# A change to a kernel

A Trainium2 kernel in raw Bass. Each change is traced through the code before it is run; then its result is given, and at the end why.

## The inputs

From the reference program:

~~~python
kernel_name = 'mk_macaron_d1_jaxref_r4_aebc8a'
_drawn_inputs = setup_inputs
def setup_inputs(seed: int=0):
    np.random.seed(seed)
    _w = jnp.asarray
    def _L0_attn_setup():
        import jax, jax.numpy as jnp
        import numpy as np
        NUM_HEADS = 16
        LN_EPS = 1e-05
        FEAT_EPS = 0.0001
        key = jax.random.key(seed)
        ks = jax.random.split(key, 4)
        B, L, D = (2, 512, 256)
        scale = 0.02
        return {'x': jax.random.normal(ks[0], (B, L, D), dtype=jnp.float32), 'Wqkv': jax.random.normal(ks[1], (3 * D, D), dtype=jnp.float32) * scale, 'bqkv': jnp.zeros((3 * D,), dtype=jnp.float32), 'Wout': jax.random.normal(ks[2], (D, D), dtype=jnp.float32) * scale, 'bout': jnp.zeros((D,), dtype=jnp.float32), 'gamma': jnp.ones((D,), dtype=jnp.float32), 'beta': jnp.zeros((D,), dtype=jnp.float32)}
    _L0_attn_in = _L0_attn_setup()
    def _L0_ffn_setup():
        import jax, jax.numpy as jnp
        import numpy as np
        BLOCK = 16
        _GRID = jnp.array([0.0, 0.5, 1.0, 1.5, 2.0, 3.0, 4.0, 6.0], dtype=jnp.float32)
        _MID = jnp.array([0.25, 0.75, 1.25, 1.75, 2.5, 3.5, 5.0], dtype=jnp.float32)
        def fp4_quant_dequant(x):
            shape = x.shape
            xb = x.reshape(shape[:-1] + (shape[-1] // BLOCK, BLOCK))
            scale = jnp.max(jnp.abs(xb), axis=-1, keepdims=True) / 6.0
            scale = jnp.maximum(scale, jnp.float32(1e-12))
            xn = xb / scale
            idx = jnp.searchsorted(_MID, jnp.abs(xn))
            q = _GRID[idx] * jnp.sign(xn) * scale
            return q.reshape(shape)
        def fp4_linear(x, w):
            xq = fp4_quant_dequant(x)
            wq = fp4_quant_dequant(w)
            return jnp.einsum('bsk,nk->bsn', xq, wq)
        key = jax.random.key(seed)
        k1, k2, k3, k4 = jax.random.split(key, 4)
        H, I = (256, 704)
        x = jax.random.normal(k1, (4, 1024, H), dtype=jnp.float32)
        w_gate = jax.random.normal(k2, (I, H), dtype=jnp.float32) * 0.02
        w_up = jax.random.normal(k3, (I, H), dtype=jnp.float32) * 0.02
        w_down = jax.random.normal(k4, (H, I), dtype=jnp.float32) * 0.02
        return {'x': x, 'w_gate': w_gate, 'w_up': w_up, 'w_down': w_down}
    _L0_ffn_in = _L0_ffn_setup()
    _d = {'L0_attn_x': _L0_attn_in['x'], 'L0_attn_Wqkv': _L0_attn_in['Wqkv'], 'L0_attn_bqkv': _L0_attn_in['bqkv'], 'L0_attn_Wout': _L0_attn_in['Wout'], 'L0_attn_bout': _L0_attn_in['bout'], 'L0_attn_gamma': _L0_attn_in['gamma'], 'L0_attn_beta': _L0_attn_in['beta'], 'L0_ffn_w_gate': _L0_ffn_in['w_gate'], 'L0_ffn_w_up': _L0_ffn_in['w_up'], 'L0_ffn_w_down': _L0_ffn_in['w_down']}
    _x0 = _d['L0_attn_x']
    _d['L0_attn_x'] = jax.random.normal(jax.random.fold_in(jax.random.key(seed), 1), (16, 1024, 256), dtype=_x0.dtype)
    del _x0
    return _d
def setup_inputs(seed=0):
    import zlib
    import numpy as np
    out = dict(_drawn_inputs(seed))
    spreads = {'L0_attn_bqkv': (0.0, 0.1),
     'L0_attn_bout': (0.0, 0.1),
     'L0_attn_gamma': (1.0, 0.2),
     'L0_attn_beta': (0.0, 0.1)}
    factors = {'L0_ffn_w_gate': 3.281, 'L0_ffn_w_up': 3.259, 'L0_ffn_w_down': 3.286}
    for name, (base, spread) in spreads.items():
        noise = np.random.default_rng([zlib.crc32(name.encode()), seed]).standard_normal(out[name].shape)
        drawn = base * np.exp(spread * noise) if base else spread * noise
        out[name] = jnp.asarray(drawn.astype(out[name].dtype))
    for name, factor in factors.items():
        out[name] = (out[name] * factor).astype(out[name].dtype)
    return out
~~~

## The kernel

This version passes the check below. Parts that the changes do not touch are left out, as marked.

~~~python
from contextlib import ExitStack
from dataclasses import dataclass
from typing import Callable
import math
import concourse.bass as bass
from concourse import mybir
F32 = mybir.dt.float32
F16 = mybir.dt.float16
BF16 = mybir.dt.bfloat16
I16 = mybir.dt.int16
I32 = mybir.dt.int32
ALU = mybir.AluOpType
ACT = mybir.ActivationFunctionType
AXX = mybir.AxisListType.X
RMAX = bass.bass_isa.ReduceOp.max
P = 128
D = 256
DC = D // P
INNER = 704
SUB = P // 2
BLK = 16
XB = D // BLK
HB = INNER // BLK
HEADS, E = 16, 16
# ... lines 25 to 27 left out
EXP_MASK = 0x7F800000
# ... lines 29 to 32 left out
HL = 2 * INNER
HLC = HL // P
HIC = -(-INNER // P)
# ... lines 36 to 44 left out
TURN = 8
ATTN_TURN = 4
def in_order(eng, step, first, end):
    for i in range(first, end):
        step(eng, i, i % 2)
def in_turns(eng, step, first, end, turn):
# ... lines 51 to 65 stand in the diff
    in_order(eng, attn, attn_end, N + ahead - 7)
    for k in range(7):
        attn(eng, N + ahead - 7 + k, (N + ahead - 7 + k) % 2)
# ... lines 69 to 75 stand in the diff
    CH = L // P
    x_t = x.rearrange("b (c p) d -> (b c) p d", p=P)
    out_t = out.rearrange("b (c p) d -> (b c) p d", p=P)
    with ExitStack() as whole:
        def sem(name):
            return whole.enter_context(nc.semaphore(name))
        def sbuf(name, shape, dt=F32, scope=whole):
            return scope.enter_context(nc.sbuf_tensor(name, shape, dt))
# ... lines 84 to 86 left out
        wd_hi = sbuf("wd_hi", [P, HLC, D], F16)
        wd_lo = sbuf("wd_lo", [P, HIC, D], F16)
        unscale = sbuf("unscale", [P, 4])
        ident = sbuf("ident", [P, P])
# ... lines 91 to 95 left out
        A = attention_constants(sbuf, N)
        area = (nc.sbuf_base + 31) // 32 * 32
        sbuf("stage_area", [P, (nc.sbuf_usable_end - nc.sbuf_base) // 4 - 16])
        def at(name, offset, shape, dt=F32):
            return nc.alloc_sbuf_tensor_at(name, shape, dt, offset=area + offset)
        x_loaded, stored = sem("x_loaded"), sem("stored")
        attn_added = sem("attn_added")
        ffn_sems = {n: sem("ffn_" + n) for n in FFN_SEMS}
# ... lines 104 to 110 stand in the diff
        block = whole.enter_context(nc.Block())
# ... lines 112 to 201 stand in the diff
    sync: Callable = None
    vector: Callable = None
    gpsimd: Callable = None
    scalar: Callable = None
    tensor: Callable = None
@dataclass
class FfnWeights:
# ... lines 209 to 216 stand in the diff
    lower: Callable
# ... lines 218 to 234 stand in the diff
    bias: Callable
    turn: Callable
    turned: Callable
def prepare_ffn(nc, sem, scratch, wg, wu, wd, wgu_hi, wgu_lo, wd_hi, wd_lo, unscale, ident, ident16, minus_half, eps, minus_one, offsets):
    COLS = DC * INNER
# ... lines 240 to 245 stand in the diff
        def sb(shape, dt=F32):
            nonlocal taken
            cols = math.prod(shape[1:]) * (1 if dt == F32 else 0.5)
            first, taken = taken, taken + -(-int(cols) // 8) * 8
            part = scratch[0:shape[0], first:first + int(cols)]
            return part if dt == F32 else part.bitcast(dt)
        raw = [sb([P, COLS]) for _ in names]
        scale, inv = [[sb([P, NB]) for _ in names] for _ in range(2)]
        quarter = [sb([P, COLS], I16) for _ in names]
        odd, q = [[sb([P, COLS], F16) for _ in names] for _ in range(2)]
# ... lines 256 to 267 stand in the diff
        def load_gate_up(sp):
            for w, src in zip(GATE_UP, (wg, wu)):
                for kc in range(DC):
                    sp.dma_start(raw[w][kc * SUB:(kc + 1) * SUB].rearrange("p (t k) -> p t k", t=RT),
                                 src[:, kc * P:(kc + 1) * P].rearrange("(t p) k -> p t k", p=SUB)).then_inc(loaded[w], 16)
        def load_down(sp):
            sp.dma_start(raw[DOWN].rearrange("p (t k) -> p t k", t=DC), wd.rearrange("(t p) k -> p t k", p=P)).then_inc(loaded[DOWN], 16)
# ... lines 275 to 280 stand in the diff
            nc.gpsimd.memset(minus_one[:], -1.0).then_inc(zeroed, 1)
            nc.gpsimd.memset(offsets[:, 0:1], 0.5).then_inc(zeroed, 1)
            nc.gpsimd.memset(offsets[:, 1:2], -HALF_MIN / 8.0).then_inc(zeroed, 1)
            pool.wait_ge(ident_done, 2)
# ... lines 285 to 294 stand in the diff
            n_step += 1
            ins.then_inc(step, 1)
        def then(dve, ins):
# ... lines 298 to 314 stand in the diff
                then(dve, nc.vector.tensor_scalar(unscale[:, at], pow2[:, at], 1.0 / WS, 0.5 * HALF_MIN, ALU.mult, ALU.mult))
            else:
                then(dve, nc.vector.tensor_scalar(unscale[:, at], pow2[:, at], 1.0 / WS, None, ALU.mult))
        def values(dve, w):
            dve.wait_ge(odd_ready, w + 1)
            mark(nc.vector.tensor_scalar(q[w].bitcast(I16), odd[w].bitcast(I16), TO_CODE, TO_CODE, ALU.add, ALU.subtract))
            then(dve, nc.vector.tensor_scalar(scale[w], scale[w], up2[:, w:w + 1], None, ALU.mult))
            nc.vector.tensor_tensor(blocks(raw[w]), blocks(q[w]), over_block(scale[w], NB), ALU.mult).then_inc(val_ready, 1)
        def by_chunk(w):
            return raw[w].rearrange("p (c h) -> p c h", c=DC) if w == DOWN else raw[w]
        def upper(act, w):
            act.wait_ge(val_ready, w + 1)
            if w == DOWN:
                nc.scalar.activation(hi_down[:, :, 0:INNER], by_chunk(w), ACT.Copy)
                nc.scalar.activation(hi_down[:, :, INNER:], by_chunk(w)[:, :, 0:SUB], ACT.Copy).then_inc(hi_ready, 1)
            else:
                nc.scalar.activation(hi[w], raw[w], ACT.Copy).then_inc(hi_ready, 1)
        def lower(dve, w):
            dve.wait_ge(val_ready, w + 1)
            dve.wait_ge(hi_ready, w + 1)
            if w == DOWN:
                nc.vector.tensor_tensor(lo_down[:, :, 0:INNER], by_chunk(w), hi_down[:, :, 0:INNER], ALU.subtract).then_inc(lo_ready, 1)
            else:
                nc.vector.tensor_tensor(lo[w], raw[w], hi[w], ALU.subtract).then_inc(lo_ready, 1)
        sets = ([], [])
        for w in GATE_UP:
            for n, dst in ((0, wgu_hi), (1, wgu_lo)):
                for a, b in ((0, RT // 2 + 1), (RT // 2 + 1, RT)):
# ... lines 343 to 355 stand in the diff
        def turn_sets(pe, n, first, end):
            for s in range(first, end):
                part, src, _ = sets[n][s]
                pe.wait_ge((hi_ready, lo_ready)[n], part)
                if s >= 2:
                    pe.wait_ge(copied[n], s - 1)
# ... lines 362 to 388 stand in the diff
                nc.scalar.activation(sets[0][s][2], from_bank(0, s), ACT.Copy).then_inc(hi_copied, 1)
        def copies_lo(dve, first, end):
            for s in range(first, end):
                dve.wait_ge(lo_turned, s + 1)
                nc.vector.tensor_copy(sets[1][s][2], from_bank(1, s)).then_inc(lo_copied, 1)
# ... lines 394 to 400 stand in the diff
X_AHEAD = 4
W = INNER + D
def ffn_places(**first):
    places, at = {}, 45696
    for name, size in (("h_unscale", 512), ("neg_mean", 4), ("var", 4), ("rstd", 4), ("shift", 4), ("scale", 4 * (W // BLK)), ("h_scale_hi", 2 * HB), ("h_scale_lo", 4 * HB), ("h_top", 4), ("h_pow2", 4), ("h_rpow2", 4)):
# ... lines 406 to 415 left out
def ffn(nc, S, T, at, N, half, x_sb, x_t, out_t, wgu_hi, wgu_lo, wd_hi, wd_lo, unscale, minus_half, eps, minus_one, offsets,
        x_loaded, attn_added, stored):
    base, round_base = half * N, half * (N + X_AHEAD)
    with ExitStack() as scope:
        place = FFN_PLACES[half]
        def sb(name, shape, dt=F32):
            return at(f"ffn{half}_{name}", place[name], shape, dt)
        def pair(name, shape, dt=F32):
            return [at(f"ffn{half}_{name}{j}", place[name][j], shape, dt) for j in range(2)]
        def psum(name, shape, dt=F32):
            return scope.enter_context(nc.psum_tensor(f"ffn{half}_{name}", shape, dt))
# ... lines 427 to 445 left out
        if half == 0:
            ps_gu = [psum(f"ps_gu{j}", [P, 3 * 512]) for j in range(2)]
            ps_down = psum("ps_down", [P, 512])
            per_block = psum("per_block", [P, 2, 256])
        else:
            per_block = psum("per_block", [P, 2, 256])
            ps_gu = [psum(f"ps_gu{j}", [P, 3 * 512]) for j in range(2)]
            ps_down = psum("ps_down", [P, 512])
        amax, inv = per_block[:, 0, 0:W // BLK], per_block[:, 1, 0:W // BLK]
        def ready(eng, name, t, k=1, per=1):
            eng.wait_ge(S[name], (t + base) * per + k)
        def freed(eng, name, t, bufs, per=1):
# ... lines 458 to 460 left out
        def turned(eng, name, t, par):
# ... lines 462 to 471 left out
        def in_round(r):
            if not valid(r, N) and not valid(r + X_AHEAD, N):
                return None
            return slice(0 if valid(r, N) else INNER, W if valid(r + X_AHEAD, N) else INNER)
        def blocks_in(cols):
            return slice(cols.start // BLK, cols.stop // BLK)
        def load(sp, t):
            if not (isinstance(t, int) and t == 0):
                sp.wait_ge(x_loaded, t * 16)
# ... lines 481 to 487 stand in the diff
            if valid(tx, N):
                ready(sp, "x_split", tx)
                sp.sem_inc(S["turn"], 1)
                freed(sp, "up_done", tx, 2)
                sp.sem_inc(S["turn"], 1)
                sp.dma_start_transpose(xT[par][:], x_hl[par][:]).then_inc(S["xT" + even_odd], 16)
            if valid(th, N):
                ready(sp, "h_split", th)
                sp.sem_inc(S["turn"], 1)
                freed(sp, "down_done", th, 2)
                sp.sem_inc(S["turn"], 1)
                sp.dma_start_transpose(hT[par][:], h_hl[par][:]).then_inc(S["hT" + even_odd], 16)
            if half == 1 and valid(to, N):
                ready(sp, "added", to)
                sp.sem_inc(S["turn"], 1)
                sp.dma_start(out_t[to], x_sb[:, to, :]).then_inc(stored, 16)
        def vector_step(dve, i, par):
            oth = 1 - par
            th, tx, ta = i, i + X_AHEAD, i - 4
            front, back = in_round(i), in_round(i - 1)
            if valid(th, N):
                ready(dve, "up_done", th)
                ready(dve, "silu", th)
                nc.vector.scalar_tensor_tensor(hx[par][:, 0:INNER], ps_gu[par][:, INNER:2 * INNER], unscale[:, 1:2], silu[:], ALU.mult, ALU.mult).then_inc(S["h"], 1)
# ... lines 512 to 517 left out
            if front:
# ... lines 519 to 521 left out
                at = blocks_in(front)
# ... lines 523 to 559 left out
        def gpsimd_step(pool, i, par):
            th, tx, ts = i - 2, i + 2, i + 5
# ... lines 562 to 661 left out
PAIRS = P // (2 * E)
VW = E + 1
# ... lines 664 to 685 left out
    def sb(name, shape, dt=F32):
        return sbuf("attn_" + name, shape, dt)
# ... lines 688 to 696 left out
def attention(nc, S, at, N, x_sb, A, ident, minus_half, eps, F, attn_added, set_up):
    unscale, o_scale, one, rows, causal, diag, even, odd, of_pair, of_pair_eps, eps2, own, ones3, bout3, feat_eps, keep = (
        A.unscale, A.o_scale, A.one, A.rows, A.causal, A.diag, A.even, A.odd, A.of_pair, A.of_pair_eps, A.eps2, A.own, A.ones3, A.bout3, A.feat_eps, A.keep)
    with ExitStack() as scope:
        def sb(name, shape, dt=F32):
            return at("attn_" + name, ATTN_PLACES[name], shape, dt)
        def pair(name, shape, dt=F32):
            return [at(f"attn_{name}{j}", ATTN_PLACES[name][j], shape, dt) for j in range(2)]
        def psum(name, shape, dt=F32):
            return scope.enter_context(nc.psum_tensor("attn_" + name, shape, dt))
# ... lines 707 to 721 left out
        first, second = sb("first", [P, DC, PAIRS, VW]), sb("second", [P, DC, PAIRS, VW])
        mid = pair("mid", [P, DC, PAIRS, VW])
        before = pair("before", [P, DC, PAIRS, VW])
# ... lines 725 to 736 left out
        def ready(eng, name, t, k=1, per=1):
            eng.wait_ge(S[name], t * per + k)
        def freed(eng, name, t, bufs, per=1):
# ... lines 740 to 760 left out
        def turned(eng, name, t, par):
# ... lines 762 to 765 left out
        def sync_step(sp, i, par):
            tx, tv, to, oth = i + 3, i + 1, i - 1, 1 - par
# ... lines 768 to 770 left out
                sp.sem_inc(S["turn"], 1)
                freed(sp, "num_done", tv, 2)
                sp.sem_inc(S["turn"], 1)
# ... lines 774 to 778 left out
                sp.sem_inc(S["turn"], 1)
                freed(sp, "proj_done", to, 2)
                sp.sem_inc(S["turn"], 1)
# ... lines 782 to 784 left out
                sp.sem_inc(S["turn"], 1)
                freed(sp, "v_done", tx, 2)
                sp.sem_inc(S["turn"], 1)
# ... lines 788 to 825 left out
                nc.vector.scalar_tensor_tensor(by_head(before[par][:]), by_head(mid[oth][:]), column(keep, i), by_head(second[:]), ALU.mult, ALU.add).then_inc(S["before"], 1)
# ... lines 827 to 853 left out
        def gpsimd_step(pool, i, par):
            oth = 1 - par
            tn, tx, tm, to, tb, tz = i + 3, i + 2, i - 1, i - 2, i - 3, i - 3
# ... lines 857 to 873 left out
                pool.sem_inc(S["turn"], 1)
# ... lines 875 to 903 left out
                pool.sem_inc(S["turn"], 1)
# ... lines 905 to 907 left out
        def scalar_step(act, i, par):
            oth = 1 - par
            tn, tf, to = i + 3, i + 1, i - 2
# ... lines 911 to 956 left out
        def tensor_step(pe, i, par):
            oth = 1 - par
            tf, tn, to = i + 1, i - 1, i - 2
# ... lines 960 to 1020 left out
            if valid(i, N):
                ready(pe, "k_nat", i)
                pe.sem_inc(S["turn"], 1)
# ... lines 1024 to 1026 left out
                pe.sem_inc(S["turn"], 1)
# ... lines 1028 to 1035 left out
            if valid(to, N):
                turned(pe, "oT", to, par)
                freed(pe, "z_gamma", to, 1)
                nc.tensor.matmul(ps_z[:, 0:D], ones3[:], bout3[:], start=True, stop=False)
                terms = three_terms(oT[par])
                for n, (aT, w, k) in enumerate(terms):
                    last = nc.tensor.matmul(ps_z[:, 0:D].rearrange("p (t m) -> p t m", t=DC), aT, w[:, QT:, k], start=False, stop=(n == len(terms) - 1))
# ... lines 1043 to 1049 stand in the diff
        nonlocal taken
        cols = math.prod(shape[1:]) * (1 if dt == F32 else 0.5)
        first, taken = taken, taken + -(-int(cols) // 8) * 8
        part = scratch[0:shape[0], first:first + int(cols)]
# ... lines 1054 to 1067 stand in the diff
    zero_rows, centred, with_bias = sem("attn_zero_rows"), sem("attn_w_centred"), sem("attn_w_with_bias")
    causal_ready, pair_ready = sem("attn_causal"), sem("attn_pairs")
    LOADS = 5 + 2 * DC + 2 * (HEADS // 2)
    parts = (slice(0, QT * D), slice(QT * D, (QT + DC) * D))
    def load(sp):
        sp.dma_start(raw[:, 0:2 * DC, :], wqkv[0:2 * D].rearrange("(t p) k -> p t k", p=P)).then_inc(loaded, 16)
        for n in range(DC):
            for g in range(2):
# ... lines 1076 to 1085 stand in the diff
        sp.wait_ge(split, 2)
        part, dst = ((hi, A.w_hi), (lo, A.w_lo))[k % 2]
        n = (QT + DC) // 2
        at = slice(k // 2 * n, (k // 2 + 1) * n)
        sp.dma_start_transpose(dst[:, at].rearrange("p t c m -> p (t c) m"), part[:, at.start * D:at.stop * D]).then_inc(S["w_turned"], 16)
    def turned(sp):
        sp.wait_ge(S["w_turned"], 64)
    def gpsimd(pool):
        nc.gpsimd.memset(causal_all, 1.0).then_inc(filled, 1)
        nc.gpsimd.memset(diag[:], 1.0).then_inc(filled, 1)
        nc.gpsimd.memset(keep[:], 1.0).then_inc(filled, 1)
        nc.gpsimd.memset(A.feat_eps[:], FEAT_EPS).then_inc(done, 1)
        nc.gpsimd.memset(A.ones3[:], 1.0).then_inc(done, 1)
        nc.gpsimd.memset(bout3[:], 0.0).then_inc(zero_rows, 1)
        nc.gpsimd.memset(A.one[:], 1.0).then_inc(done, 1)
        nc.gpsimd.memset(eps2[:, 0:1], LN_EPS).then_inc(done, 1)
        pool.wait_ge(filled, 3)
        nc.gpsimd.affine_select(out=causal_all, in_=causal_all, compare_op=ALU.is_ge, fill=0.0, base=0,
# ... lines 1104 to 1107 left out
        nc.gpsimd.affine_select(out=diag[:], in_=diag[:], compare_op=ALU.is_ge, fill=0.0, base=E - 1,
                                pattern=[[0, DC], [E, 2 * PAIRS]], channel_multiplier=-1).then_inc(diag_ready, 1)
        nc.gpsimd.memset(keep[:].rearrange("p (b c) -> p b c", c=CH)[:, :, 0:1], 0.0).then_inc(done, 1)
    def masks(act):
        act.wait_ge(causal_ready, 1)
        for a in range(2):
            at = slice(a * SUB, (a + 1) * SUB)
            nc.scalar.activation(A.causal[at], causal_all[at, at], ACT.Copy).then_inc(done, 1)
    def centre(pool):
# ... lines 1117 to 1121 left out
    n_step = 0
    def mark(ins):
        nonlocal n_step
        n_step += 1
        ins.then_inc(step, 1)
    def then(dve, ins):
        mark(ins)
        dve.wait_ge(step, n_step)
    def tops(dve):
        dve.wait_ge(diag_ready, 1)
        nc.vector.tensor_reduce(A.even[:], diag[:].rearrange("p c (j a) -> p c a j", a=2)[:, 0, 0, :], AXX, ALU.max).then_inc(even_ready, 1)
        nc.vector.tensor_reduce(in_pair, diag[:, 0, :].rearrange("p (j a) -> p j a", a=2), AXX, ALU.max).then_inc(pair_ready, 1)
        nc.vector.tensor_tensor(A.own[:], diag[:, :, 0:PAIRS], diag[:, :, PAIRS:], ALU.add).then_inc(done, 1)
        dve.wait_ge(with_bias, 2)
        for w, at in enumerate(parts):
            last = nc.vector.tensor_reduce(top[:, w:w + 1], raw_all[:, at], AXX, ALU.max, apply_absolute_value=True)
        last.then_inc(top_ready, 1)
        dve.wait_ge(even_ready, 1)
        nc.vector.tensor_scalar(A.odd[:], A.even[:], -1.0, 1.0, ALU.mult, ALU.add).then_inc(done, 1)
# ... lines 1141 to 1155 stand in the diff
        mark(nc.vector.tensor_scalar(o_down, o_down, 1.0 / WS, None, ALU.mult))
        nc.vector.tensor_scalar(unscale[:, 0:1], pow2[:, 0:1], 1.0 / WS, None, ALU.mult).then_inc(done, 1)
        nc.vector.tensor_scalar(unscale[:, 1:2], pow2[:, 0:1], -1.0 / WS, None, ALU.mult).then_inc(done, 1)
        nc.vector.tensor_scalar(o_scale[:, 0:1], o_up, WS, None, ALU.mult).then_inc(done, 1)
        dve.wait_ge(step, n_step)
        nc.vector.tensor_copy(o_scale[:, 2:3], o_down).then_inc(done, 1)
        then(dve, nc.vector.tensor_scalar(o_scale[:, 1:2], pow2[:, 1:2], 1.0 / WS, o_down, ALU.mult, ALU.mult))
        then(dve, nc.vector.reciprocal(z_up, o_scale[:, 1:2]))
    def upper(act):
        act.wait_ge(scaled, 1)
        for w, at in enumerate(parts):
            nc.scalar.activation(hi[:, at], raw_all[:, at], ACT.Copy, scale=up2[:, w:w + 1]).then_inc(hi_ready, 1)
    def lower(dve):
        dve.wait_ge(scaled, 1)
        for w, at in enumerate(parts):
            dve.wait_ge(hi_ready, w + 1)
            nc.vector.scalar_tensor_tensor(lo[:, at], raw_all[:, at], up2[:, w:w + 1], hi[:, at], ALU.mult, ALU.subtract).then_inc(split, 1)
    def bias_rows(dve):
        dve.wait_ge(zero_rows, 1)
        mark(nc.vector.tensor_scalar(eps2[:, 1:2], z_up, LN_EPS, z_up, ALU.mult, ALU.mult))
        then(dve, nc.vector.tensor_scalar(spare, rows[0:3, 0, :], z_up[0:3], None, ALU.mult))
        for k in range(2):
            then(dve, nc.vector.tensor_copy(part3[k], spare))
            then(dve, nc.vector.tensor_tensor(spare, spare, part3[k], ALU.subtract))
# ... lines 1180 to 1186 stand in the diff
    import numpy as _np
    import concourse.bacc as _bacc
    from concourse import mybir as _mybir
    from concourse.bass_utils import run_bass_kernel_spmd as _run
    nc = _bacc.Bacc("TRN2", target_bir_lowering=False, num_devices=1)
    arrays, args = {}, []
    for name in _INS:
        a = _np.ascontiguousarray(inputs[name])
        arrays[f"in_{name}"] = a
        args.append(nc.dram_tensor(f"in_{name}", a.shape, _mybir.dt.from_np(a.dtype), kind="ExternalInput").ap())
    shape = arrays["in_L0_attn_x"].shape
    args.append(nc.dram_tensor("out", shape, _mybir.dt.float32, kind="ExternalOutput").ap())
# ... lines 1199 to 1201 left out
~~~

## The check

Each version is built for the chip and then run in the instruction-level simulator with its race detector on. The run must end, and the outputs must be finite and agree with the reference within bounds. A version can fail by a data race, a semaphore race, a deadlock, NaN or inf, wrong values, a read of memory that it has not written, or a refusal by the build. The simulator fills memory that was never written with NaN and refuses most reads of bytes that still belong to an earlier tile.

## Change 1, to the kernel above

~~~diff
--- before.py
+++ after.py
@@ -51,15 +51,15 @@
     with eng.Fori(first, end - turn + 1, turn) as i:
         for k in range(turn):
             step(eng, i + k, (first + k) % 2)
-FIRST = 6
+FIRST, DEPTH = 12, 6
 def stages(eng, N, ffn_0, attn, ffn_1, ffn_ahead=6):
     first, ahead = FIRST, 4
     def loop_end(n_ahead, begin, turn):
         return begin + (N - n_ahead - begin) // turn * turn
     in_turns(eng, ffn_0, first, loop_end(ffn_ahead, first, TURN), TURN)
-    in_order(eng, ffn_0, loop_end(ffn_ahead, first, TURN), N + first - 2 * ahead)
+    in_order(eng, ffn_0, loop_end(ffn_ahead, first, TURN), N + DEPTH - 2 * ahead)
     for k in range(2 * ahead):
-        ffn_0(eng, N + first - 2 * ahead + k, k % 2)
+        ffn_0(eng, N + DEPTH - 2 * ahead + k, k % 2)
         attn(eng, k - ahead, k % 2)
     attn_end = loop_end(ahead, ahead, ATTN_TURN)
     in_turns(eng, attn, ahead, attn_end, ATTN_TURN)
@@ -69,7 +69,7 @@
         ffn_1(eng, k - 6, k % 2)
     in_order(eng, ffn_1, 1, first)
     in_turns(eng, ffn_1, first, loop_end(6, first, TURN), TURN)
-    in_order(eng, ffn_1, loop_end(6, first, TURN), N + first)
+    in_order(eng, ffn_1, loop_end(6, first, TURN), N + DEPTH)
 def macaron(nc, x, wqkv, bqkv, wout, bout, gamma, beta, wg, wu, wd, out):
     B, L, _ = x.shape
     N = B * L // P
@@ -104,7 +104,7 @@
         attn_sems = {n: sem("attn_" + n) for n in ATTN_SEMS}
         scratch = x_sb[:].rearrange("p n d -> p (n d)")
         of_ffn = prepare_ffn(nc, sem, scratch[:, 38 * D:], wg, wu, wd, wgu_hi, wgu_lo, wd_hi, wd_lo, unscale, ident, ident16, minus_half, eps, minus_one, offsets)
-        of_attn = prepare_attention(nc, sem, attn_sems, scratch[:, 105 * D:], CH, wqkv, bqkv, wout, bout, gamma, beta, ident, A)
+        of_attn = prepare_attention(nc, sem, attn_sems, scratch[:, 105 * D:], CH, wqkv, bqkv, wout, bout, gamma, beta, ident, of_ffn.top, of_ffn.all_powers_at, A)
         of_ffn_0, of_ffn_1 = [ffn(nc, ffn_sems, attn_sems, at, N, half, x_sb, x_t, out_t, wgu_hi, wgu_lo, wd_hi, wd_lo, unscale,
                                   minus_half, eps, minus_one, offsets, x_loaded, attn_added, stored) for half in range(2)]
         of_attn_steps = attention(nc, attn_sems, at, N, x_sb, A, ident, minus_half, eps, ffn_sems, attn_added, sem("attn_set_up"))
@@ -112,90 +112,106 @@
         @block.sync
         def _(sp):
             ffn_step = of_ffn_0.sync
+            in_order(sp, ffn_step, -9, -8)
             of_ffn.load_gate_up(sp)
-            ffn_step(sp, -14, 0)
+            in_order(sp, ffn_step, -8, -7)
             of_ffn.load_down(sp)
+            in_order(sp, ffn_step, -7, -6)
             of_attn.load(sp)
-            in_order(sp, ffn_step, -13, 2)
+            in_order(sp, ffn_step, -6, -5)
+            of_attn.load_v(sp, 0, 4)
+            in_order(sp, ffn_step, -5, -4)
+            of_attn.load_v(sp, 4, 8)
+            in_order(sp, ffn_step, -4, -3)
+            of_attn.load_rows(sp)
+            in_order(sp, ffn_step, -3, 1)
+            of_ffn.turn_hi(sp)
+            in_order(sp, ffn_step, 1, 2)
+            of_ffn.turn_lo(sp)
+            in_order(sp, ffn_step, 2, 8)
             for k in range(4):
                 of_attn.turn(sp, k)
-                ffn_step(sp, 2 + k, k % 2)
+                ffn_step(sp, 8 + k, k % 2)
             of_ffn.drained(sp)
             of_attn.turned(sp)
-            stages(sp, N, ffn_step, of_attn_steps.sync, of_ffn_1.sync, 14)
+            stages(sp, N, ffn_step, of_attn_steps.sync, of_ffn_1.sync, 9)
             sp.wait_ge(stored, 16 * N)
         @block.vector
         def _(dve):
             ffn_step = of_ffn_0.vector
             of_ffn.scales(dve, 0)
             of_ffn.scales(dve, 1)
+            of_ffn.tops(dve, 0)
             of_ffn.powers(dve, 0, 2)
+            in_order(dve, ffn_step, -6, -3)
             of_ffn.values(dve, 0)
+            of_ffn.values(dve, 1)
+            in_order(dve, ffn_step, -3, -2)
+            of_ffn.lower(dve, 0)
+            of_ffn.lower(dve, 1)
+            of_ffn.copies_lo(dve, 0, 4)
+            in_order(dve, ffn_step, -2, -1)
             of_ffn.scales(dve, 2)
-            of_ffn.lower(dve, 0)
-            of_ffn.values(dve, 1)
-            of_ffn.powers(dve, 2, 3)
-            of_ffn.copies_lo(dve, 0, 2)
-            in_order(dve, ffn_step, -6, -3)
-            of_ffn.lower(dve, 1)
-            of_ffn.values(dve, 2)
-            of_ffn.copies_lo(dve, 2, 4)
-            in_order(dve, ffn_step, -3, -2)
-            of_ffn.lower(dve, 2)
-            in_order(dve, ffn_step, -2, -1)
-            of_ffn.copies_lo(dve, 4, 6)
             of_attn.tops(dve)
             in_order(dve, ffn_step, -1, 0)
+            of_ffn.tops(dve, 1)
+            of_ffn.powers(dve, 2, 3)
+            of_attn.take_powers(dve)
+            in_order(dve, ffn_step, 0, 1)
+            of_ffn.values(dve, 2)
+            in_order(dve, ffn_step, 1, 2)
+            of_ffn.lower(dve, 2)
+            in_order(dve, ffn_step, 2, 3)
             of_attn.powers(dve)
-            in_order(dve, ffn_step, 0, 1)
+            in_order(dve, ffn_step, 3, 5)
             of_attn.lower(dve)
-            in_order(dve, ffn_step, 1, 2)
+            in_order(dve, ffn_step, 5, 7)
             of_attn.bias(dve)
-            in_order(dve, ffn_step, 2, FIRST)
+            in_order(dve, ffn_step, 7, FIRST)
             stages(dve, N, ffn_step, of_attn_steps.vector, of_ffn_1.vector)
         @block.gpsimd
         def _(pool):
             ffn_step = of_ffn_0.gpsimd
             of_ffn.gpsimd(pool)
             of_attn.gpsimd(pool)
-            of_ffn.reduce(pool, 0)
-            of_ffn.reduce(pool, 1)
-            of_ffn.reduce(pool, 2)
-            in_order(pool, ffn_step, -6, -3)
+            in_order(pool, ffn_step, -6, -1)
             of_attn.centre(pool)
-            in_order(pool, ffn_step, -3, -1)
-            of_attn.reduce(pool)
             in_order(pool, ffn_step, -1, FIRST)
             stages(pool, N, ffn_step, of_attn_steps.gpsimd, of_ffn_1.gpsimd)
         @block.scalar
         def _(act):
             ffn_step = of_ffn_0.scalar
             of_attn.masks(act)
+            in_order(act, ffn_step, -6, -5)
             of_ffn.rounds(act, 0)
+            in_order(act, ffn_step, -5, -4)
             of_ffn.rounds(act, 1)
+            in_order(act, ffn_step, -4, -2)
             of_ffn.upper(act, 0)
-            in_order(act, ffn_step, -6, -5)
+            of_ffn.upper(act, 1)
+            of_ffn.copies_hi(act, 0, 4)
+            in_order(act, ffn_step, -2, 0)
             of_ffn.rounds(act, 2)
-            in_order(act, ffn_step, -5, -4)
-            of_ffn.upper(act, 1)
-            of_ffn.copies_hi(act, 0, 2)
-            in_order(act, ffn_step, -4, -3)
-            of_ffn.copies_hi(act, 2, 4)
-            in_order(act, ffn_step, -3, -2)
+            in_order(act, ffn_step, 0, 1)
             of_ffn.upper(act, 2)
-            in_order(act, ffn_step, -2, -1)
-            of_ffn.copies_hi(act, 4, 8)
-            in_order(act, ffn_step, -1, 1)
+            in_order(act, ffn_step, 1, 4)
             of_attn.upper(act)
-            in_order(act, ffn_step, 1, FIRST)
+            in_order(act, ffn_step, 4, FIRST)
             stages(act, N, ffn_step, of_attn_steps.scalar, of_ffn_1.scalar)
         @block.tensor
         def _(pe):
             ffn_step = of_ffn_0.tensor
+            of_ffn.turn_tops(pe, 0)
+            of_ffn.all_powers(pe, 0)
             of_ffn.tensor_gate_up(pe)
             in_order(pe, ffn_step, -6, 1)
-            of_ffn.tensor_down(pe)
-            in_order(pe, ffn_step, 1, FIRST)
+            of_attn.tops_made(pe)
+            of_ffn.turn_tops(pe, 1)
+            of_ffn.all_powers(pe, 1)
+            in_order(pe, ffn_step, 1, 4)
+            of_ffn.down_turned(pe)
+            in_order(pe, ffn_step, 4, 5)
+            in_order(pe, ffn_step, 5, FIRST)
             stages(pe, N, ffn_step, of_attn_steps.tensor, of_ffn_1.tensor)
 @dataclass
 class Programs:
@@ -209,8 +225,8 @@
     load_gate_up: Callable
     load_down: Callable
     gpsimd: Callable
-    reduce: Callable
     scales: Callable
+    tops: Callable
     powers: Callable
     values: Callable
     upper: Callable
@@ -218,17 +234,26 @@
     rounds: Callable
     copies_hi: Callable
     copies_lo: Callable
+    turn_tops: Callable
+    all_powers: Callable
     tensor_gate_up: Callable
-    tensor_down: Callable
+    turn_hi: Callable
+    turn_lo: Callable
+    down_turned: Callable
     drained: Callable
+    top: object
+    all_powers_at: object
 @dataclass
 class AttentionWeights:
     load: Callable
+    load_v: Callable
+    load_rows: Callable
     gpsimd: Callable
     masks: Callable
     centre: Callable
     tops: Callable
-    reduce: Callable
+    tops_made: Callable
+    take_powers: Callable
     powers: Callable
     upper: Callable
     lower: Callable
@@ -240,6 +265,7 @@
     NB = COLS // BLK
     RT = INNER // SUB
     GATE_UP, DOWN = (0, 1), 2
+    PREPARED = 9
     with ExitStack() as scope:
         names = ("gate", "up", "down")
         taken = 0
@@ -256,12 +282,18 @@
         hi, lo = [[sb([P, COLS], F16) for _ in GATE_UP] for _ in range(2)]
         hi_down = sb([P, DC * (INNER + SUB)], F16).rearrange("p (c h) -> p c h", c=DC)
         lo_down = sb([P, DC * HIC * P], F16).rearrange("p (c h) -> p c h", c=DC)
-        top, gtop, pow2, up2 = [sb([P, 4]) for _ in range(4)]
-        scope.enter_context(nc.psum_tensor("ps_first_tile", [P, 3, 512]))
+        top = [sb([P, P]) for _ in range(2)]
+        diag = [sb([P, 4], BF16) for _ in range(2)]
+        ones = sb([P, P], BF16)
+        gtop = sb([P, 2])
+        pow2, up2 = [sb([P, 4]) for _ in range(2)]
+        first_tile = scope.enter_context(nc.psum_tensor("ps_first_tile", [P, 3, 512]))
         ps = scope.enter_context(nc.psum_tensor("ps_prep", [P, 4, 1024], F16))
+        ps_tops = [(bank[:, 0:P], bank[:, P:P + 4]) for bank in (first_tile[:, 0], ps[:, 3].bitcast(F32))]
         loaded = [sem(f"w_loaded_{n}") for n in names]
         zeroed, ident_done = sem("prep_zeroed"), sem("ident_done")
-        step, top_ready, gtop_ready = sem("prep_step"), sem("prep_top"), sem("prep_gtop")
+        step, top_ready, top_turned = sem("prep_step"), sem("prep_top"), sem("prep_top_turned")
+        diag_ready, pow_ready, turned = sem("prep_diag"), sem("prep_pow"), sem("prep_down_turned")
         y_ready, quarter_ready, odd_ready = sem("prep_y"), sem("prep_quarter"), sem("prep_odd")
         val_ready, hi_ready, lo_ready = sem("prep_val"), sem("prep_hi"), sem("prep_lo")
         hi_turned, lo_turned, hi_copied, lo_copied = sem("prep_hi_turned"), sem("prep_lo_turned"), sem("prep_hi_copied"), sem("prep_lo_copied")
@@ -275,6 +307,9 @@
         def gpsimd(pool):
             nc.gpsimd.memset(ident[:], 0.0).then_inc(ident_done, 1)
             nc.gpsimd.memset(ident16[:], 0.0).then_inc(ident_done, 1)
+            nc.gpsimd.memset(top[0], 0.0).then_inc(zeroed, 1)
+            nc.gpsimd.memset(top[1], 0.0).then_inc(zeroed, 1)
+            nc.gpsimd.memset(ones, 1.0).then_inc(zeroed, 1)
             nc.gpsimd.memset(lo_down[:, :, INNER:], 0.0).then_inc(zeroed, 1)
             nc.gpsimd.memset(minus_half[:], -0.5).then_inc(zeroed, 1)
             nc.gpsimd.memset(eps[:], LN_EPS).then_inc(zeroed, 1)
@@ -285,10 +320,7 @@
             for m in (ident, ident16):
                 nc.gpsimd.affine_select(out=m[:], in_=m[:], compare_op=ALU.not_equal, fill=1.0, base=0,
                                         pattern=[[-1, P]], channel_multiplier=1).then_inc(ident_done, 1)
-            pool.wait_ge(zeroed, 6)
-        def reduce(pool, w):
-            pool.wait_ge(top_ready, w + 1)
-            nc.gpsimd.partition_all_reduce(gtop[:, w:w + 1], top[:, w:w + 1], P, RMAX).then_inc(gtop_ready, 1)
+            pool.wait_ge(zeroed, PREPARED)
         n_step = 0
         def mark(ins):
             nonlocal n_step
@@ -298,17 +330,26 @@
             mark(ins)
             dve.wait_ge(step, n_step)
         def scales(dve, w):
+            if w == 0:
+                dve.wait_ge(zeroed, PREPARED)
+                dve.wait_ge(ident_done, 4)
             dve.wait_ge(loaded[w], 16 if w == DOWN else 16 * DC)
             then(dve, nc.vector.tensor_reduce(inv[w], blocks(raw[w]), AXX, ALU.max, apply_absolute_value=True))
-            nc.vector.tensor_reduce(top[:, w:w + 1], inv[w], AXX, ALU.max).then_inc(top_ready, 1)
+            nc.vector.tensor_reduce(top[w // DOWN][:, w:w + 1], inv[w], AXX, ALU.max).then_inc(top_ready, 1)
             then(dve, nc.vector.tensor_scalar(scale[w], inv[w], 1.0 / (6.0 * HALF_MIN), MIN_SCALE / HALF_MIN, ALU.mult, ALU.max))
             then(dve, nc.vector.reciprocal(inv[w], scale[w]))
             nc.vector.tensor_tensor(blocks(raw[w]), blocks(raw[w]), over_block(inv[w], NB), ALU.mult).then_inc(y_ready, 1)
+        def tops(dve, n):
+            dve.wait_ge(top_turned, n + 1)
+            most = gtop[:, n:n + 1]
+            then(dve, nc.vector.tensor_reduce(most, ps_tops[n][0], AXX, ALU.max))
+            then(dve, nc.vector.tensor_scalar(most, most, 1e-30, None, ALU.max))
+            then(dve, nc.vector.tensor_scalar(most.bitcast(I32), most.bitcast(I32), EXP_MASK, None, ALU.bitwise_and))
+            nc.vector.tensor_scalar(diag[n], ident[:, 0:4], most, None, ALU.mult).then_inc(diag_ready, 1)
         def powers(dve, first, end):
             at = slice(first, end)
-            dve.wait_ge(gtop_ready, end)
-            then(dve, nc.vector.tensor_scalar(pow2[:, at], gtop[:, at], 1e-30, None, ALU.max))
-            then(dve, nc.vector.tensor_scalar(pow2[:, at].bitcast(I32), pow2[:, at].bitcast(I32), EXP_MASK, None, ALU.bitwise_and))
+            dve.wait_ge(pow_ready, first // DOWN + 1)
+            then(dve, nc.vector.tensor_copy(pow2[:, at], ps_tops[first // DOWN][1][:, at]))
             then(dve, nc.vector.reciprocal(up2[:, at], pow2[:, at]))
             mark(nc.vector.tensor_scalar(up2[:, at], up2[:, at], WS, None, ALU.mult))
             if first == DOWN:
@@ -343,13 +384,6 @@
                     src = [(hi, lo)[n][w][:, t * P:(t + 1) * P] for t in range(a, b)]
                     at = slice(w * INNER + a * SUB, w * INNER + b * SUB)
                     sets[n].append((w + 1, src, dst[:, :, at].rearrange("p c (t j) -> p c t j", j=SUB)))
-        for n, part, dst, nch in ((0, hi_down, wd_hi, HLC), (1, lo_down, wd_lo, HIC)):
-            for c in range(0, nch, 3):
-                m = min(3, nch - c)
-                begin = [(c + j) * P if n == 1 or (c + j) * P < INNER else (c + j) * P - INNER for j in range(m)]
-                src = [part[:, t, b:b + P] for b in begin for t in range(DC)]
-                sets[n].append((DOWN + 1, src, dst[:, c:c + m, :].rearrange("p c n -> p (c n)")))
-        GU_SETS = 2 * len(GATE_UP)
         copied = (hi_copied, lo_copied)
         def bank(n, s):
             return ps[:, 2 * n + s % 2]
@@ -362,27 +396,41 @@
                 for j, a in enumerate(src):
                     last = nc.tensor.transpose(bank(n, s)[:, j * P:(j + 1) * P], a, ident16[:])
                 last.then_inc((hi_turned, lo_turned)[n], 1)
+        def turn_tops(pe, n):
+            if n == 0:
+                pe.wait_ge(ident_done, 4)
+            pe.wait_ge(top_ready, DOWN + n)
+            nc.tensor.transpose(ps_tops[n][0], top[n], ident[:]).then_inc(top_turned, 1)
+        def all_powers(pe, n):
+            pe.wait_ge(diag_ready, n + 1)
+            nc.tensor.matmul(ps_tops[n][1], ones, diag[n], start=True, stop=True).then_inc(pow_ready, 1)
         def tensor_gate_up(pe):
-            pe.wait_ge(ident_done, 4)
             for w in GATE_UP:
                 for n in range(2):
                     turn_sets(pe, n, 2 * w, 2 * w + 2)
-            for n in range(2):
-                pe.wait_ge(copied[n], GU_SETS)
-        def tensor_down(pe):
-            for n in range(2):
-                turn_sets(pe, n, GU_SETS, len(sets[n]))
             drained(pe)
+        def turn_hi(sp):
+            sp.wait_ge(hi_ready, DOWN + 1)
+            for t in range(DC):
+                at = slice(t * P, (t + 1) * P)
+                sp.dma_start_transpose(wd_hi[:, 0:HIC, at], hi_down[:, t, :]).then_inc(turned, 16)
+                sp.dma_start_transpose(wd_hi[:, HIC:HLC, at], hi_down[:, t, SUB:INNER]).then_inc(turned, 16)
+        def turn_lo(sp):
+            sp.wait_ge(lo_ready, DOWN + 1)
+            for t in range(DC):
+                sp.dma_start_transpose(wd_lo[:, :, t * P:(t + 1) * P], lo_down[:, t, :]).then_inc(turned, 16)
+        def down_turned(eng):
+            eng.wait_ge(turned, 3 * DC * 16)
         def rounds(act, w):
             if w == 0:
-                act.wait_ge(zeroed, 6)
+                act.wait_ge(zeroed, PREPARED)
             act.wait_ge(y_ready, w + 1)
             nc.scalar.activation(quarter[w], raw[w], ACT.Identity, bias=offsets[:, 0:1], scale=4.0 / HALF_MIN).then_inc(quarter_ready, 1)
             act.wait_ge(quarter_ready, w + 1)
             nc.scalar.activation(odd[w], quarter[w], ACT.Identity, bias=offsets[:, 1:2], scale=HALF_MIN / 4.0).then_inc(odd_ready, 1)
         def from_bank(n, s):
             part = bank(n, s)[:, 0:len(sets[n][s][1]) * P]
-            return part.rearrange("p (t c j) -> p c t j", c=DC, j=SUB) if s < GU_SETS else part
+            return part.rearrange("p (t c j) -> p c t j", c=DC, j=SUB)
         def copies_hi(act, first, end):
             for s in range(first, end):
                 act.wait_ge(hi_turned, s + 1)
@@ -394,7 +442,9 @@
         def drained(eng):
             for n in range(2):
                 eng.wait_ge(copied[n], len(sets[n]))
-        return FfnWeights(load_gate_up, load_down, gpsimd, reduce, scales, powers, values, upper, lower, rounds, copies_hi, copies_lo, tensor_gate_up, tensor_down, drained)
+        return FfnWeights(load_gate_up, load_down, gpsimd, scales, tops, powers, values, upper, lower, rounds, copies_hi, copies_lo, turn_tops, all_powers,
+                          tensor_gate_up, turn_hi, turn_lo, down_turned, drained,
+                          top[1], ps_tops[1][1])
 FFN_SEMS = ("added", "neg_mean", "var", "var_eps", "rstd", "shift", "xn", "x_scale_hi", "x_scale_lo", "x_split", "turn", "xT_even", "xT_odd",
             "gate_done", "up_done", "silu", "h", "h_scale_hi", "h_unscale", "h_scale_lo", "h_split", "hT_even", "hT_odd",
             "down_done", "h_top", "h_pow2", "h_rpow2", "amax", "scale", "inv", "y", "quarter", "odd", "q")
@@ -481,7 +531,7 @@
                 sp.sem_inc(S["turn"], 1)
             sp.dma_start(x_sb[:, t, :], x_t[t]).then_inc(x_loaded, 16)
         def sync_step(sp, i, par):
-            tx, th, tl, to = i + 2, i - 2, i + 14, i - 6
+            tx, th, tl, to = i + 2, i - 2, i + 9, i - 6
             even_odd = ("_even", "_odd")[par]
             if half == 0 and valid(tl, N):
                 load(sp, tl)
@@ -1043,7 +1093,7 @@
                 last.then_inc(S["proj_done"], 1)
         return Programs(sync_step, vector_step, gpsimd_step, scalar_step, tensor_step)
 CONSTS = 14
-def prepare_attention(nc, sem, S, scratch, CH, wqkv, bqkv, wout, bout, gamma, beta, ident, A):
+def prepare_attention(nc, sem, S, scratch, CH, wqkv, bqkv, wout, bout, gamma, beta, ident, top, all_powers_at, A):
     unscale, o_scale, rows, diag, of_pair, eps2, bout3, keep = A.unscale, A.o_scale, A.rows, A.diag, A.of_pair, A.eps2, A.bout3, A.keep
     taken = 0
     def sb(shape, dt=F32):
@@ -1054,14 +1104,14 @@
         return part if dt == F32 else part.bitcast(dt)
     raw_all, hi, lo = sb([P, (QT + DC) * D]), sb([P, (QT + DC) * D], F16), sb([P, (QT + DC) * D], F16)
     raw = raw_all.rearrange("p (t k) -> p t k", k=D)
-    top, gtop, pow2, up2 = [sb([P, 2]) for _ in range(4)]
+    pow2, up2 = [sb([P, 2]) for _ in range(2)]
     o_up, o_down, z_up = [sb([P, 1]) for _ in range(3)]
     bias = sb([P, QT])
     spare, rest = [sb([3, D]) for _ in range(2)]
     part3 = [sb([3, D], BF16) for _ in range(2)]
     causal_all = sb([P, P])
     in_pair = sb([P, PAIRS])
-    step, top_ready, gtop_ready, scaled, split = sem("qkv_step"), sem("qkv_top"), sem("qkv_gtop"), sem("qkv_scaled"), sem("qkv_split")
+    step, top_ready, scaled, split = sem("qkv_step"), sem("qkv_top"), sem("qkv_scaled"), sem("qkv_split")
     hi_ready = sem("qkv_hi")
     loaded, filled, chosen, done = sem("attn_w_loaded"), sem("attn_filled"), sem("attn_chosen"), S["consts"]
     diag_ready, even_ready = sem("attn_diag"), sem("attn_even")
@@ -1076,10 +1126,12 @@
                 sp.dma_start(raw[:, QT + n, g * P:(g + 1) * P].rearrange("p (c m) -> p c m", c=DC),
                              wout[n * P:(n + 1) * P].rearrange("p (c g m) -> p g c m", c=DC, g=2)[:, g]).then_inc(loaded, 16)
         sp.dma_start(bias[:, 0:2 * DC], bqkv[0:2 * D].rearrange("(t p) -> p t", p=P), allow_slow_non_contiguous=True).then_inc(loaded, 16)
-        for j in range(HEADS // 2):
+    def load_v(sp, first, end):
+        for j in range(first, end):
             pair_of = slice(2 * D + j * 2 * E, 2 * D + (j + 1) * 2 * E)
             sp.dma_start(raw[j * E:(j + 1) * E, 2 * DC:QT, :], wqkv[pair_of].rearrange("(a e) k -> e a k", a=2)).then_inc(loaded, 16)
             sp.dma_start(bias[j * E:(j + 1) * E, 2 * DC:QT], bqkv[pair_of].rearrange("(a e) -> e a", a=2), allow_slow_non_contiguous=True).then_inc(loaded, 16)
+    def load_rows(sp):
         for j, v in enumerate((bout, gamma, beta)):
             sp.dma_start(rows[:, j, :], v.unsqueeze(0).to_broadcast([P, D])).then_inc(loaded, 16)
     def turn(sp, k):
@@ -1141,15 +1193,13 @@
         dve.wait_ge(pair_ready, 1)
         then(dve, nc.vector.tensor_tensor(of_pair[:], in_pair[:, 0:2], in_pair[:, 2:4], ALU.add))
         nc.vector.tensor_scalar(A.of_pair_eps[:], of_pair[:], FEAT_EPS, None, ALU.mult).then_inc(done, 1)
-    def reduce(pool):
-        pool.wait_ge(top_ready, 1)
-        nc.gpsimd.partition_all_reduce(gtop, top, P, RMAX).then_inc(gtop_ready, 1)
+    def tops_made(pe):
+        pe.wait_ge(top_ready, 1)
+    def take_powers(dve):
+        mark(nc.vector.tensor_copy(pow2, all_powers_at[:, 0:2]))
     def powers(dve):
-        dve.wait_ge(gtop_ready, 1)
-        then(dve, nc.vector.tensor_scalar(pow2, gtop, 1e-30, None, ALU.max))
+        dve.wait_ge(step, n_step)
         then(dve, nc.vector.tensor_scalar(o_down, pow2[:, 0:1], float(D), None, ALU.mult))
-        mark(nc.vector.tensor_scalar(pow2.bitcast(I32), pow2.bitcast(I32), EXP_MASK, None, ALU.bitwise_and))
-        then(dve, nc.vector.tensor_scalar(o_down.bitcast(I32), o_down.bitcast(I32), EXP_MASK, None, ALU.bitwise_and))
         mark(nc.vector.reciprocal(up2, pow2))
         then(dve, nc.vector.reciprocal(o_up, o_down))
         nc.vector.tensor_scalar(up2, up2, WS, None, ALU.mult).then_inc(scaled, 1)
@@ -1180,7 +1230,7 @@
         then(dve, nc.vector.tensor_scalar(rest, part3[0], ident[0:3, 0:1], None, ALU.mult))
         then(dve, nc.vector.scalar_tensor_tensor(rest, part3[1], ident[0:3, 1:2], rest, ALU.mult, ALU.add))
         nc.vector.scalar_tensor_tensor(bout3[0:3, :], spare, ident[0:3, 2:3], rest, ALU.mult, ALU.add).then_inc(done, 1)
-    return AttentionWeights(load, gpsimd, masks, centre, tops, reduce, powers, upper, lower, bias_rows, turn, turned)
+    return AttentionWeights(load, load_v, load_rows, gpsimd, masks, centre, tops, tops_made, take_powers, powers, upper, lower, bias_rows, turn, turned)
 _INS = ["L0_attn_x", "L0_attn_Wqkv", "L0_attn_bqkv", "L0_attn_Wout", "L0_attn_bout", "L0_attn_gamma", "L0_attn_beta",
         "L0_ffn_w_gate", "L0_ffn_w_up", "L0_ffn_w_down"]
 def kernel(**inputs):
~~~

### Trace

1. The diff, in order.
 - `stages`: `FIRST` becomes 12 and `DEPTH` 6 takes over the tail bounds.
 - Call site: attention preparation receives `of_ffn.top` and `of_ffn.all_powers_at`.
 - Sync: x loads run 9 ahead instead of 14, the weight loads are spread out, and `turn_hi`/`turn_lo` are added.
 - Vector, gpsimd, scalar and tensor programs are reordered; both `reduce` calls go.
 - `prepare_ffn`: `top[0..1]`, `diag`, `ones` in scratch; `ps_tops` in `first_tile` bank 0 and `ps[:, 3]`; semaphores top_turned, diag_ready, pow_ready, turned; the down weights leave the PE sets for DMA transposes.
 - `prepare_attention`: own `top`/`gtop` go, the load is split in three, powers come from PSUM.

2. Loop bounds. N = 16*1024/128 = 128. For sync, `loop_end(9, 12, 8)` = 12 + 107//8*8 = 116; the last loop trip is i = 115 and loads tile 124. In-order steps run 116..125, then 126..133 with parity `k % 2`, and 126 is even. Other engines get 12 + 110//8*8 = 116 as well. ffn_1 runs 1..11, 12..115, 116..133. No step is skipped or doubled.

3. Scratch space. It starts at tile 38; attention's starts at 105, leaving 67*256 = 17152 floats. raw 4224, scale/inv 528, quarter 2112, odd/q 4224, hi/lo 2816, hi_down 768 and lo_down 768 make 15440; top 256, diag 16, ones 64, gtop 8, pow2/up2 16 bring it to 15800. It fits. Attention's scratch only shrinks.

4. Constants. The `zeroed` increments are top twice, ones, lo_down, minus_half, eps, minus_one, offsets twice: 9, equal to `PREPARED`. Vector waits for it in `scales(dve, 0)`. Scalar now runs step -6 before `rounds(act, 0)` holds its wait. Could it read one of these constants early? `of_attn.masks(act)` comes first and waits `causal_ready`, which Pool raises in `of_attn.gpsimd`, after `pool.wait_ge(zeroed, PREPARED)`. That order holds.

5. The maximum by transpose. `top[0]` is zeroed, then columns 0 and 1 are written, `top_ready` reaches 2, and PE transposes into bank 0. Row w then holds column w, and the reduction gives one maximum per partition. After the mask each is a power of two, exact in BF16, and `diag` is nonzero only at (j, j). `ones`.T @ `diag` puts power j into column j on all partitions. For n = 1, attention writes columns 0 and 1 of `top[1]`, and `w // DOWN` = 1 puts down in column 2; `powers(dve, 2, 3)` and `all_powers_at[:, 0:2]` read those same columns. PE waits both counters: `tops_made`, then `top_ready` ≥ 3.

6. Does `o_down` change value? Formerly it was the mask of top times 256; now it is the masked power times 256. Multiplying by 2^8 moves only the exponent, so the values agree.

7. PSUM banks. In allocation order `first_tile` is banks 0-2 and `ps` banks 3-6. Later ps_gu0 is 0-2, ps_gu1 3-5, ps_down 6, per_block 7. `ps_tops[1]` shares bank 6 with odd lo sets, but `drained(pe)` stands before `turn_tops(pe, 1)`. The Trainium skill says any two engines in one bank and quadrant collide: the matmul waits `diag_ready`, which follows Vector's read of the transpose, and Vector's copy waits `pow_ready`. Tile 0's down product reaches bank 6 only after `h` of Vector step 0, issued after `take_powers`. Bank 0 is next written once gate weights exist, after `powers(dve, 0, 2)`.

8. The down layout. `wd_hi[:, 0:HIC, at]` takes 768 columns of `hi_down[:, t, :]`, six chunks; the sixth is h 640..703 plus 0..63. `wd_hi[:, HIC:HLC, at]` takes 64:704, 640 columns, five chunks. The old `begin` gave 0..640, then 64, 192 and on: the same. lo has six chunks with the tail zeroed. Types are 2-byte; offsets of 128, 256 and 1536 bytes keep 32-byte alignment.

9. Two transpose streams corrupt each other, states the Trainium skill. All the printed transposes are issued from `sp`, so there is one stream.

10. Deadlock on the way in. Scalar passes steps -6..-3 with both rounds, then `upper` needs `val_ready`; Vector issues values 0 and 1 after its step -4, before step -3. PE's sets alternate hi and lo for each w, and ACT and DVE copy them in order. `of_attn.tops` needs `with_bias` from `centre`, after Pool step -2; `load_rows` completes the 1 + 4 + 1 + 16 + 3 = 25 loads before sync step -3. `rounds(act, 2)` needs `scales(dve, 2)`, already issued.

11. Vector's `tops(dve, 1)` stands before its step 0 and waits for PE past its step 0. Would PE step 0 need Vector step 0? Gate/up of tile 0 or 1 needs xT from sync steps -2 or -1, fed by rounds up to Vector step -1; `h` of tile 0 belongs to Vector step 0 and serves a later down product. The PE step body is left out, but nothing printed makes a cycle.

12. Sync at `turn_hi` waits `hi_ready` 3: upper(2) follows values(2), which follows Vector step 0, and x is loaded through tile 9. `turn_lo` needs lower(2) after Vector step 1, with xT of tile 1 already issued. `of_attn.turn` before step 8 needs `split`, made before Vector step 5. All advance.

13. The new operand with least cover is PE's read of `wd_hi`/`wd_lo`. `turned` totals 2*2*16 + 2*16 = 96 = `3 * DC * 16`, waited for before PE step 4. Sync issues hT of tile 0 in its step 2 (`th = i - 2`) and Vector consumes down at `i - 4`, so PE does down of tile 0 at step 3 or 4. Step 4 is safe; step 3 would read the weights before that wait. The deciding lines are left out. Sync's `freed(sp, "down_done", th, 2)` at step i names tile i-4, which fits down of tile i-4 at PE step i.

14. Overwriting scratch: tile 92, over hi_down, is loaded at step 83, after sync has waited `down_done` of tiles that follow `down_turned`. So the removed down sets in `drained` leave no gap. Net semaphore growth is two.

15. Every printed order closes. The riskiest access is PE's first read of `wd_hi`, held by `eng.wait_ge(turned, 3 * DC * 16)` before step 4; a race there is the main alternative. The forecast is a pass.

Verdict before the run: it passes the check (chance of passing: 70 in 100).

### Result

The version passed the check. It also gave the right result on a Trainium2 chip.

## Why change 1 passed

A near version failed with a data race:

~~~text
PsumBankConflict: PSUM bank conflict (core 0): DVE WRITE(ffn0_per_block) and the earlier PE WRITE(ps_tops) both use PSUM bank 7, partitions 0-31, and nothing orders them: the earlier instruction is PE instruction #65 and engine DVE is only synchronized with PE instructions through #46.
Prior Instruction I-8623 :  PE Matmult wait:S[prep_top]>=3 out=[dt.float32@ps_tops_set+64:[[512, 128], [1, 128]]] in=[dt.float32@ident_set:[[128, 128], [1, 128]], dt.float32@x_sb_set+25296:[[32768, 128], [1, 128]]] start_tensor_calc=True stop_tensor_calc=True is_transpose=True tile_size=(128, 128) tile_position=(0, 0)  update:S[prep_top_turned]++1
[cut]
~~~

From that version to this one (the hunks that bear on the fault; 15 others are left out):

~~~diff
--- before.py
+++ after.py
@@ -153,7 +153,9 @@
             in_order(dve, ffn_step, -2, -1)
             of_ffn.scales(dve, 2)
+            of_attn.tops(dve)
             in_order(dve, ffn_step, -1, 0)
             of_ffn.tops(dve, 1)
             of_ffn.powers(dve, 2, 3)
+            of_attn.take_powers(dve)
             in_order(dve, ffn_step, 0, 1)
             of_ffn.values(dve, 2)
@@ -292,8 +288,7 @@
         gtop = sb([P, 2])
         pow2, up2 = [sb([P, 4]) for _ in range(2)]
-        scope.enter_context(nc.psum_tensor("ps_first_tile", [P, 3, 512]))
+        first_tile = scope.enter_context(nc.psum_tensor("ps_first_tile", [P, 3, 512]))
         ps = scope.enter_context(nc.psum_tensor("ps_prep", [P, 4, 1024], F16))
-        per_block = scope.enter_context(nc.psum_tensor("ps_tops", [P, 2, 256]))
-        ps_tops = (per_block[:, 0, 64:64 + P], per_block[:, 1, 64:68])
+        ps_tops = [(bank[:, 0:P], bank[:, P:P + 4]) for bank in (first_tile[:, 0], ps[:, 3].bitcast(F32))]
         loaded = [sem(f"w_loaded_{n}") for n in names]
         zeroed, ident_done = sem("prep_zeroed"), sem("ident_done")
@@ -348,5 +343,5 @@
             dve.wait_ge(top_turned, n + 1)
             most = gtop[:, n:n + 1]
-            then(dve, nc.vector.tensor_reduce(most, ps_tops[0], AXX, ALU.max))
+            then(dve, nc.vector.tensor_reduce(most, ps_tops[n][0], AXX, ALU.max))
             then(dve, nc.vector.tensor_scalar(most, most, 1e-30, None, ALU.max))
             then(dve, nc.vector.tensor_scalar(most.bitcast(I32), most.bitcast(I32), EXP_MASK, None, ALU.bitwise_and))
@@ -355,5 +350,5 @@
             at = slice(first, end)
             dve.wait_ge(pow_ready, first // DOWN + 1)
-            then(dve, nc.vector.tensor_copy(pow2[:, at], ps_tops[1][:, at]))
+            then(dve, nc.vector.tensor_copy(pow2[:, at], ps_tops[first // DOWN][1][:, at]))
             then(dve, nc.vector.reciprocal(up2[:, at], pow2[:, at]))
             mark(nc.vector.tensor_scalar(up2[:, at], up2[:, at], WS, None, ALU.mult))
@@ -406,8 +401,8 @@
                 pe.wait_ge(ident_done, 4)
             pe.wait_ge(top_ready, DOWN + n)
-            nc.tensor.transpose(ps_tops[0], top[n], ident[:]).then_inc(top_turned, 1)
+            nc.tensor.transpose(ps_tops[n][0], top[n], ident[:]).then_inc(top_turned, 1)
         def all_powers(pe, n):
             pe.wait_ge(diag_ready, n + 1)
-            nc.tensor.matmul(ps_tops[1], ones, diag[n], start=True, stop=True).then_inc(pow_ready, 1)
+            nc.tensor.matmul(ps_tops[n][1], ones, diag[n], start=True, stop=True).then_inc(pow_ready, 1)
         def tensor_gate_up(pe):
             for w in GATE_UP:
~~~

The riskiest spot is where the new maxima sit in PSUM. `turn_tops(pe, 1)` starts once `top_ready` reaches 3 and the attention tops are made. Vector produces both just before `in_order(dve, ffn_step, -1, 0)` and waits for `top_turned` only afterwards, in `of_ffn.tops(dve, 1)`. Vector's step -1 can therefore run beside the transpose.

The near version put `ps_tops` in its own `per_block`, bank 7, which the ffn's `per_block` reuses. Its message names the `prep_top>=3` transpose into `ps_tops` and a Vector write of `ffn0_per_block` that nothing orders. That write is likely the one of step -1; the Vector instruction is cut.

This version takes `first_tile[:, 0]` and `ps[:, 3]`, banks 0 and 6. The preparation no longer writes bank 7. Bank 6 was drained by `drained(pe)`, and it next serves `ps_down`, which needs an `h` that Vector issues after `take_powers`. Bank 0 is reused by `ps_gu0` only after Vector's `copies_lo`, issued after `powers(dve, 0, 2)`.

The rule, one bank and quadrant for one engine at a time unless ordered, comes from the Trainium skill's PSUM page and the message; the addresses come from the code. The chip run is reported as right.

The trace in hindsight. Step 7 decided it: it placed both `ps_tops` in banks 0 and 6, `per_block` in bank 7, and closed the reuse of each bank. It did not ask which Vector step runs beside the second transpose.

Step 1 is false in "both `reduce` calls go": four calls go, three of `of_ffn.reduce` and one of `of_attn.reduce`. The sums 15800, 116, 25 and 96 recount.

Step 13 left open whether tile 0's down product could run at PE step 3, before `down_turned`. Steps 4, 11 and 13 rested in part on left-out lines: the increment of `causal_ready`, the PE step body and the body of `freed`.

To carry over. When setup work borrows a PSUM bank while pipeline steps already run, list which engines those steps send to that bank between the borrower's write and the wait that closes it.
